# A change to a kernel

A Trainium2 kernel in Tile for eight cores. Each change is traced through the code before it is run; then its result is given, and at the end why.

## The inputs

From the reference program:

~~~python
kernel_name = 'mk_recurrent_d1_jaxref_r4_b42087'
~~~

The reference program's inputs, by name, type and shape, before any split over the cores:

~~~text
L0_attn_hidden_states: bfloat16 [4, 512, 1024]
L0_attn_Wq: bfloat16 [1024, 1024]
L0_attn_Wk: bfloat16 [1024, 1024]
L0_attn_Wv: bfloat16 [1024, 1024]
L0_attn_Wo: bfloat16 [1024, 1024]
L0_ffn_weight: bfloat16 [1024, 1024]
L0_ffn_bias: bfloat16 [1024]
L0_ffn_gate_w: bfloat16 [8, 1024]
L0_ffn_in_channel_scale: bfloat16 [8, 1024]
L0_ffn_out_channel_scale: bfloat16 [8, 1024]
~~~

## The kernel

This version passes the check below.

~~~python
import numpy as np
import ml_dtypes
import concourse.bass as bass
import concourse.tile as tile
from concourse import mybir
from concourse.libnrt import (
    PhysicalAddress,
    get_dma_mask_from_physical,
    logical_to_physical_core_id,
)
BF = mybir.dt.bfloat16
F32 = mybir.dt.float32
ACT = mybir.ActivationFunctionType
ALU = mybir.AluOpType
AX = mybir.AxisListType
POOL = mybir.EngineType.Pool
SP = mybir.EngineType.SP
def input_shard_spec():
    batch = ("core_a", "core_b")
    return {
        "L0_attn_hidden_states": (batch, None, None),
        "L0_attn_Wq": (None, "hbm"),
        "L0_attn_Wk": (None, "hbm"),
        "L0_attn_Wv": (None, "hbm"),
        "L0_attn_Wo": (None, "hbm"),
        "L0_ffn_weight": ("hbm", None),
        "L0_ffn_bias": ("hbm",),
        "L0_ffn_out_channel_scale": (None, "hbm"),
    }
def _tables():
    inv = 1.0 / 10000.0 ** (np.arange(0, 64, 2, dtype=np.float32) / 64)
    ang = np.arange(512, dtype=np.float32)[None, :] * inv[:, None].astype(np.float32)
    cs = np.stack([np.cos(ang), np.sin(ang)], axis=1)
    return np.tile(cs, (4, 1, 1)).astype(ml_dtypes.bfloat16)
def kernel(tc: tile.TileContext, ins: dict, outs: list) -> None:
    nc = tc.nc
    out = outs[0]
    x = ins["L0_attn_hidden_states"]
    cs_dram = nc.inline_tensor(_tables(), name="rot_tables")
    id_dram = nc.inline_tensor(np.eye(128, dtype=ml_dtypes.bfloat16), name="ident128")
    from contextlib import ExitStack
    with ExitStack() as st:
        cst = st.enter_context(tc.sbuf_pool(name="cst", bufs=1))
        wk = st.enter_context(tc.sbuf_pool(name="wk", bufs=2))
        pmm = st.enter_context(tc.psum_pool(name="pmm", bufs=2))
        ps_ = st.enter_context(tc.psum_pool(name="ps", bufs=4))
        pt_ = st.enter_context(tc.psum_pool(name="pt", bufs=2))
        peerT = [cst.tile([128, 4, 128], BF, name=f"peerT{q}") for q in range(4)]
        gath = [cst.tile([128, 8, 512], BF, name=f"gath{q}") for q in range(4)]
        x_sb = [cst.tile([128, 1024], BF, name=f"x{t}") for t in range(4)]
        Wv = cst.tile([128, 8, 512], BF, name="Wv")
        Wq = cst.tile([128, 8, 512], BF, name="Wq")
        Wk = cst.tile([128, 8, 512], BF, name="Wk")
        Wo_own = cst.tile([128, 4, 512], BF, name="Wo_own")
        Wo_peer = cst.tile([128, 4, 512], BF, name="Wo_peer")
        wt = [cst.tile([128, 1024], BF, name=f"wt{i}") for i in range(4)]
        gate = cst.tile([8, 1024], BF, name="gate")
        ics = cst.tile([8, 1024], BF, name="ics")
        ocs = cst.tile([8, 512], BF, name="ocs")
        bias_b = cst.tile([128, 512], BF, name="bias_b")
        cs = cst.tile([128, 2, 512], BF, name="cs")
        ident = cst.tile([128, 128], BF, name="ident")
        for t in range(4):
            nc.sync.dma_start(x_sb[t][:], x[0, t * 128:(t + 1) * 128, :])
        nc.scalar.dma_start(ident[:], id_dram[:, :])
        nc.scalar.dma_start(gate[:], ins["L0_ffn_gate_w"][:, :])
        def wview(w):
            return w[:, :].rearrange("(k p) c -> p k c", p=128)
        for hh in range(2):
            nc.sync.dma_start(Wv[:, hh * 4:hh * 4 + 4, :], wview(ins["L0_attn_Wv"])[:, hh * 4:hh * 4 + 4, :])
        nc.sync.dma_start(Wk[:], wview(ins["L0_attn_Wk"]))
        nc.scalar.dma_start(cs[:], cs_dram[:, :, :])
        nc.sync.dma_start(Wq[:], wview(ins["L0_attn_Wq"]))
        nc.scalar.dma_start(ics[:], ins["L0_ffn_in_channel_scale"][:, :])
        nc.scalar.dma_start(ocs[:], ins["L0_ffn_out_channel_scale"][:, :])
        nc.scalar.dma_start(bias_b[:], ins["L0_ffn_bias"][:].rearrange("(a c) -> a c", a=1).broadcast_to([128, 512]))
        for i in range(4):
            nc.sync.dma_start(wt[i][:], ins["L0_ffn_weight"][i * 128:(i + 1) * 128, :])
        pid = nc.sync.partition_id()
        half = nc.sync.snap(pid % 2)
        wo = ins["L0_attn_Wo"]
        nc.sync.dma_start(Wo_own[:], wo[bass.ds(half * 512, 512), :].rearrange("(k p) c -> p k c", p=128))
        nc.sync.dma_start(Wo_peer[:], wo[bass.ds(512 - half * 512, 512), :].rearrange("(k p) c -> p k c", p=128))
        shared = [t[:] for t in peerT] + [t[:] for t in gath]
        cc = st.enter_context(tc.collective(replica_groups=[list(range(8))], shared_outs=shared, sems=8))
        eps = cst.tile([128, 1], F32, name="eps")
        nc.vector.memset(eps[:], 1e-5)
        vaug = [cst.tile([128, 8, 65], BF, name=f"vaug{t}") for t in range(4)]
        for t in range(4):
            nc.gpsimd.memset(vaug[t][:, :, 64:65], 1.0)
        xnT = cst.tile([128, 8, 512], BF, name="xnT")
        for t in range(4):
            stt = wk.tile([128, 2, 6], F32, name="stt")
            for c in range(2):
                nc.vector.bn_stats(stt[:, c, :], x_sb[t][:, c * 512:(c + 1) * 512])
            mv = wk.tile([128, 2], F32, name="mv")
            nc.vector.bn_aggr(mv[:], stt[:])
            rs = wk.tile([128, 1], F32, name="rs")
            nc.scalar.activation(rs[:], mv[:, 1:2], ACT.Sqrt, bias=eps[:])
            nc.vector.reciprocal(rs[:], rs[:])
            xn = wk.tile([128, 1024], BF, name="xn")
            nc.vector.tensor_scalar(xn[:], x_sb[t][:], mv[:, 0:1], rs[:], op0=ALU.subtract, op1=ALU.mult)
            pst = ps_.tile([128, 8, 128], BF, name="s")
            for k in range(8):
                nc.tensor.transpose(pst[:, k, :], xn[:, k * 128:(k + 1) * 128], ident[:])
            if t % 2 == 0:
                nc.scalar.copy(xnT[:, :, t * 128:(t + 1) * 128], pst[:])
            else:
                nc.vector.tensor_copy(xnT[:, :, t * 128:(t + 1) * 128], pst[:])
        gT = cst.tile([128, 8, 8], BF, name="gT")
        pst = pt_.tile([128, 8, 8], BF, name="t")
        for k in range(8):
            nc.tensor.transpose(pst[:, k, :], gate[:, k * 128:(k + 1) * 128], ident[0:8, 0:8])
        nc.vector.tensor_copy(gT[:], pst[:])
        for t in range(4):
            mm = pmm.tile([128, 512], F32, name="mm")
            for k in range(8):
                nc.tensor.matmul(mm[:], lhsT=xnT[:, k, t * 128:(t + 1) * 128], rhs=Wv[:, k, :], start=(k == 0), stop=(k == 7))
            nc.scalar.copy(vaug[t][:, :, 0:64], mm[:].rearrange("p (h d) -> p h d", d=64))
        lg = pt_.tile([128, 4, 8], F32, name="t")
        for t in range(4):
            for k in range(8):
                nc.tensor.matmul(lg[:, t, :], lhsT=xnT[:, k, t * 128:(t + 1) * 128], rhs=gT[:, k, :], start=(k == 0), stop=(k == 7))
        mx = cst.tile([128, 4], F32, name="mx")
        nc.vector.tensor_reduce(mx[:], lg[:], axis=AX.X, op=ALU.max)
        ex = cst.tile([128, 4, 8], F32, name="ex")
        nc.vector.tensor_tensor(ex[:], lg[:], mx[:].unsqueeze(2).broadcast_to([128, 4, 8]), op=ALU.subtract)
        nc.scalar.activation(ex[:], ex[:], ACT.Exp)
        sm = cst.tile([128, 4], F32, name="sm")
        nc.vector.tensor_reduce(sm[:], ex[:], axis=AX.X, op=ALU.add)
        nc.vector.reciprocal(sm[:], sm[:])
        rt = cst.tile([128, 4, 8], BF, name="rt")
        nc.vector.tensor_tensor(rt[:], ex[:], sm[:].unsqueeze(2).broadcast_to([128, 4, 8]), op=ALU.mult)
        rT = cst.tile([8, 512], BF, name="rT")
        prt = pt_.tile([8, 512], BF, name="t")
        for t in range(4):
            nc.tensor.transpose(prt[:, t * 128:(t + 1) * 128], rt[:, t, :], ident[:])
        nc.vector.tensor_copy(rT[:], prt[:])
        rot = {}
        PT = {}
        def proj(nm, W, g):
            raw = wk.tile([128, 2, 512], BF, name="raw")
            for e in range(2):
                mm = pmm.tile([128, 512], F32, name="mm")
                for k in range(8):
                    nc.tensor.matmul(mm[:], lhsT=W[:, k, g * 256 + e:(g + 1) * 256:2], rhs=xnT[:, k, :], start=(k == 0), stop=(k == 7))
                nc.scalar.copy(raw[:, e, :], mm[:])
            t1 = wk.tile([128, 2, 512], BF, name="t1")
            t2 = wk.tile([128, 2, 512], BF, name="t2")
            nc.vector.tensor_tensor(t1[:], raw[:], cs[:, 0:1, :].broadcast_to([128, 2, 512]), op=ALU.mult)
            nc.vector.tensor_tensor(t2[:], raw[:], cs[:, 1:2, :].broadcast_to([128, 2, 512]), op=ALU.mult)
            r = cst.tile([128, 2, 512], BF, name=f"rot_{nm}{g}")
            for e in range(2):
                nc.vector.tensor_tensor(r[:, e, :], t1[:, e, :], t2[:, 1 - e, :], op=ALU.add)
            rot[nm, g] = r
        def scores(g):
            for kt in range(4):
                N = 512 - kt * 128
                P = cst.tile([128, 4, N], BF, name=f"P{g}{kt}")
                PT[g, kt] = P
                sp = [ps_.tile([128, 512], F32, name="s") for _ in range(4)]
                for e in range(2):
                    for h in range(4):
                        rows = slice(32 * h, 32 * h + 32)
                        nc.tensor.matmul(
                            sp[h][:, 0:N],
                            lhsT=rot["k", g][rows, e, kt * 128:(kt + 1) * 128],
                            rhs=rot["q", g][rows, e, kt * 128:512],
                            start=(e == 0), stop=(e == 1), tile_position=(32 * h, 0),
                        )
                for h in range(4):
                    nc.scalar.activation(P[:, h, :], sp[h][:, 0:N], ACT.Exp, scale=0.125)
                nc.gpsimd.affine_select(
                    P[:, :, 0:128], P[:, :, 0:128], pattern=[[0, 4], [1, 128]],
                    compare_op=ALU.is_ge, fill=0.0, base=0, channel_multiplier=-1,
                )
        for g in range(2):
            proj("k", Wk, g)
            proj("q", Wq, g)
            scores(g)
        wbT = cst.tile([128, 8, 512], BF, name="wbT")
        for i in range(4):
            pst = ps_.tile([128, 8, 128], BF, name="s")
            for k in range(8):
                nc.tensor.transpose(pst[:, k, :], wt[i][:, k * 128:(k + 1) * 128], ident[:])
            nc.scalar.activation(wbT[:, :, i * 128:(i + 1) * 128], pst[:], ACT.Sign)
        xs = cst.tile([128, 8, 512], BF, name="xs")
        for k in range(8):
            pi = ps_.tile([128, 512], F32, name="s")
            nc.tensor.matmul(pi[:], lhsT=ics[:, k * 128:(k + 1) * 128], rhs=rT[:], start=True, stop=True)
            nc.vector.tensor_tensor(xs[:, k, :], pi[:], xnT[:, k, :], op=ALU.mult)
        osc = cst.tile([128, 4, 512], BF, name="osc")
        for t in range(4):
            po = ps_.tile([128, 512], F32, name="s")
            nc.tensor.matmul(po[:], lhsT=rT[:, t * 128:(t + 1) * 128], rhs=ocs[:], start=True, stop=True)
            nc.scalar.copy(osc[:, t, :], po[:])
        zz = {}
        def ffn(t):
            mm = pmm.tile([128, 512], F32, name="mm")
            for k in range(8):
                nc.tensor.matmul(mm[:], lhsT=xs[:, k, t * 128:(t + 1) * 128], rhs=wbT[:, k, :], start=(k == 0), stop=(k == 7))
            u = wk.tile([128, 512], F32, name="u")
            nc.vector.tensor_tensor(u[:], mm[:], osc[:, t, :], op=ALU.mult)
            nc.vector.tensor_tensor(u[:], u[:], bias_b[:], op=ALU.add)
            th = wk.tile([128, 512], F32, name="th")
            nc.scalar.activation(th[:], u[:], ACT.Tanh, scale=0.5)
            z = cst.tile([128, 512], F32, name=f"z{t}")
            nc.vector.scalar_tensor_tensor(z[:], th[:], 1.0, u[:], op0=ALU.add, op1=ALU.mult)
            zz[t] = z
        attT = {}
        def av(t):
            at = wk.tile([128, 8, 64], BF, name="at")
            for g in range(2):
                pa = pt_.tile([128, 4, 65], F32, name="t")
                for h in range(4):
                    for kt in range(t + 1):
                        o = (t - kt) * 128
                        nc.tensor.matmul(pa[:, h, :], lhsT=PT[g, kt][:, h, o:o + 128], rhs=vaug[kt][:, g * 4 + h, :], start=(kt == 0), stop=(kt == t))
                rc = wk.tile([128, 4, 1], F32, name="rc")
                nc.vector.reciprocal(rc[:], pa[:, :, 64:65])
                nc.vector.tensor_tensor(at[:, g * 4:(g + 1) * 4, :], pa[:, :, 0:64], rc[:].broadcast_to([128, 4, 64]), op=ALU.mult)
            aT = cst.tile([128, 4, 128], BF, name=f"aT{t}")
            pst = pt_.tile([128, 4, 128], BF, name="t")
            flat = at[:].rearrange("p h d -> p (h d)")
            for i in range(4):
                nc.tensor.transpose(pst[:, i, :], flat[:, i * 128:(i + 1) * 128], ident[:])
            nc.scalar.copy(aT[:], pst[:])
            attT[t] = aT
            for arm in tc.SwitchCoreId([POOL], n=256):
                n4 = arm.node_id_4
                me = arm.pa.phys
                ph = logical_to_physical_core_id(arm.logical ^ 1, n4)
                tgt = PhysicalAddress.from_phys(ph, node_id=n4)
                mask = get_dma_mask_from_physical(me, ph)
                assert mask == 0xFFFF
                cc.remote_dma(
                    peerT[t][:], aT[:], remote_sem=cc.sems[t],
                    pid=tgt.pnc, routing_id=tgt.rid, dma_engine_mask=mask,
                )
            cc.wait_inc(cc.sems[t], 16, acquire=[peerT[t][:]])
        def oproj(t):
            mm = pmm.tile([128, 512], F32, name="mm")
            for i in range(4):
                nc.tensor.matmul(mm[:], lhsT=attT[t][:, i, :], rhs=Wo_own[:, i, :], start=(i == 0), stop=False)
            for i in range(4):
                nc.tensor.matmul(mm[:], lhsT=peerT[t][:, i, :], rhs=Wo_peer[:, i, :], start=False, stop=(i == 3))
            y = wk.tile([128, 512], F32, name="y")
            nc.vector.scalar_tensor_tensor(y[:], mm[:], 0.5, zz[t][:], op0=ALU.mult, op1=ALU.mult)
            res = cst.tile([128, 512], BF, name=f"res{t}")
            off = nc.vector.snap(nc.vector.partition_id() % 2 * 512) if t == 0 else halfoff[0]
            halfoff[0] = off
            nc.vector.tensor_tensor(res[:], y[:], x_sb[t][:, bass.ds(off, 512)], op=ALU.add)
            for arm in tc.SwitchCoreId([POOL, SP], n=256):
                lg_ = arm.logical
                rank = lg_ % 8
                n4 = arm.node_id_4
                base = lg_ - rank
                me = arm.pa.phys
                ph = logical_to_physical_core_id(base, n4)
                tgt = PhysicalAddress.from_phys(ph, node_id=n4)
                cc.remote_dma(
                    gath[t][:, rank, :], res[:], remote_sem=cc.sems[4 + t],
                    pid=tgt.pnc, routing_id=tgt.rid,
                    dma_engine_mask=get_dma_mask_from_physical(me, ph),
                )
                if rank == 0:
                    total = sum(
                        bin(get_dma_mask_from_physical(logical_to_physical_core_id(base + r, n4), ph)).count("1")
                        for r in range(8)
                    )
                    cc.wait_inc(cc.sems[4 + t], total, acquire=[gath[t][:]])
                    nc.sync.dma_start(
                        out[:, t * 128:(t + 1) * 128, :].rearrange("b p c -> p b c"),
                        gath[t][:].rearrange("p (b h) c -> p b (h c)", b=4),
                    )
        halfoff = [None]
        av(0)
        ffn(0)
        av(1)
        oproj(0)
        ffn(1)
        av(2)
        oproj(1)
        ffn(2)
        av(3)
        oproj(2)
        ffn(3)
        oproj(3)
~~~

## The check

Each version is built for the chip and then run in the instruction-level simulator with its race detector on. The run must end, and the outputs must be finite and agree with the reference within bounds. A version can fail by a data race, a semaphore race, a deadlock, NaN or inf, wrong values, a read of memory that it has not written, or a refusal by the build. The simulator fills memory that was never written with NaN and refuses most reads of bytes that still belong to an earlier tile. Tile gives a tile its slot at its first write; tiles of one tag take their slots in the order in which the code first writes them, while other ready work may be reordered; a deadlock over slots is found when the kernel is built.

## Change 1, to the kernel above

~~~diff
--- before.py
+++ after.py
@@ -1,3 +1,4 @@
+from contextlib import ExitStack
 import numpy as np
 import ml_dtypes
 import concourse.bass as bass
@@ -38,7 +39,6 @@
     x = ins["L0_attn_hidden_states"]
     cs_dram = nc.inline_tensor(_tables(), name="rot_tables")
     id_dram = nc.inline_tensor(np.eye(128, dtype=ml_dtypes.bfloat16), name="ident128")
-    from contextlib import ExitStack
     with ExitStack() as st:
         cst = st.enter_context(tc.sbuf_pool(name="cst", bufs=1))
         wk = st.enter_context(tc.sbuf_pool(name="wk", bufs=2))
@@ -46,7 +46,8 @@
         ps_ = st.enter_context(tc.psum_pool(name="ps", bufs=4))
         pt_ = st.enter_context(tc.psum_pool(name="pt", bufs=2))
         peerT = [cst.tile([128, 4, 128], BF, name=f"peerT{q}") for q in range(4)]
-        gath = [cst.tile([128, 8, 512], BF, name=f"gath{q}") for q in range(4)]
+        pieces = [(0, 0, 512), (1, 0, 512), (2, 0, 512), (3, 0, 256), (3, 256, 256)]
+        gath = [cst.tile([128, 8, n], BF, name=f"gath{i}") for i, (_, _, n) in enumerate(pieces)]
         x_sb = [cst.tile([128, 1024], BF, name=f"x{t}") for t in range(4)]
         Wv = cst.tile([128, 8, 512], BF, name="Wv")
         Wq = cst.tile([128, 8, 512], BF, name="Wq")
@@ -55,145 +56,177 @@
         Wo_peer = cst.tile([128, 4, 512], BF, name="Wo_peer")
         wt = [cst.tile([128, 1024], BF, name=f"wt{i}") for i in range(4)]
         gate = cst.tile([8, 1024], BF, name="gate")
-        ics = cst.tile([8, 1024], BF, name="ics")
-        ocs = cst.tile([8, 512], BF, name="ocs")
+        ics4 = cst.tile([128, 1024], BF, name="ics4")
+        ocs4 = cst.tile([128, 512], BF, name="ocs4")
         bias_b = cst.tile([128, 512], BF, name="bias_b")
         cs = cst.tile([128, 2, 512], BF, name="cs")
         ident = cst.tile([128, 128], BF, name="ident")
+        warm = cst.tile([128, 1], F32, name="warm")
+        nc.vector.memset(warm[:], 0.0)
+        mhalf = cst.tile([128, 1], F32, name="mhalf")
+        nc.vector.memset(mhalf[:], -0.5)
+        nc.scalar.activation(warm[:], warm[:], ACT.Exp)
+        def wview(w):
+            return w[:, :].rearrange("(k p) c -> p k c", p=128)
         for t in range(4):
             nc.sync.dma_start(x_sb[t][:], x[0, t * 128:(t + 1) * 128, :])
         nc.scalar.dma_start(ident[:], id_dram[:, :])
         nc.scalar.dma_start(gate[:], ins["L0_ffn_gate_w"][:, :])
-        def wview(w):
-            return w[:, :].rearrange("(k p) c -> p k c", p=128)
         for hh in range(2):
             nc.sync.dma_start(Wv[:, hh * 4:hh * 4 + 4, :], wview(ins["L0_attn_Wv"])[:, hh * 4:hh * 4 + 4, :])
         nc.sync.dma_start(Wk[:], wview(ins["L0_attn_Wk"]))
-        nc.scalar.dma_start(cs[:], cs_dram[:, :, :])
+        nc.sync.dma_start(cs[:], cs_dram[:, :, :])
         nc.sync.dma_start(Wq[:], wview(ins["L0_attn_Wq"]))
-        nc.scalar.dma_start(ics[:], ins["L0_ffn_in_channel_scale"][:, :])
-        nc.scalar.dma_start(ocs[:], ins["L0_ffn_out_channel_scale"][:, :])
-        nc.scalar.dma_start(bias_b[:], ins["L0_ffn_bias"][:].rearrange("(a c) -> a c", a=1).broadcast_to([128, 512]))
         for i in range(4):
             nc.sync.dma_start(wt[i][:], ins["L0_ffn_weight"][i * 128:(i + 1) * 128, :])
+        for r in range(4):
+            nc.sync.dma_start(ics4[32 * r:32 * r + 8, :], ins["L0_ffn_in_channel_scale"][:, :])
+            nc.sync.dma_start(ocs4[32 * r:32 * r + 8, :], ins["L0_ffn_out_channel_scale"][:, :])
+        nc.sync.dma_start(bias_b[:], ins["L0_ffn_bias"][:].rearrange("(a c) -> a c", a=1).broadcast_to([128, 512]))
         pid = nc.sync.partition_id()
         half = nc.sync.snap(pid % 2)
         wo = ins["L0_attn_Wo"]
         nc.sync.dma_start(Wo_own[:], wo[bass.ds(half * 512, 512), :].rearrange("(k p) c -> p k c", p=128))
         nc.sync.dma_start(Wo_peer[:], wo[bass.ds(512 - half * 512, 512), :].rearrange("(k p) c -> p k c", p=128))
         shared = [t[:] for t in peerT] + [t[:] for t in gath]
-        cc = st.enter_context(tc.collective(replica_groups=[list(range(8))], shared_outs=shared, sems=8))
-        eps = cst.tile([128, 1], F32, name="eps")
-        nc.vector.memset(eps[:], 1e-5)
+        cc = st.enter_context(tc.collective(replica_groups=[list(range(8))], shared_outs=shared, sems=9))
         vaug = [cst.tile([128, 8, 65], BF, name=f"vaug{t}") for t in range(4)]
         for t in range(4):
             nc.gpsimd.memset(vaug[t][:, :, 64:65], 1.0)
+        rtp = cst.tile([128, 4, 4, 32], BF, name="rtp")
+        nc.gpsimd.memset(rtp[:], 0.0)
+        st.enter_context(tc.manual_schedule(engines={mybir.EngineType.PE}))
         xnT = cst.tile([128, 8, 512], BF, name="xnT")
-        for t in range(4):
-            stt = wk.tile([128, 2, 6], F32, name="stt")
-            for c in range(2):
-                nc.vector.bn_stats(stt[:, c, :], x_sb[t][:, c * 512:(c + 1) * 512])
+        xns = {}
+        def norm(t):
             mv = wk.tile([128, 2], F32, name="mv")
-            nc.vector.bn_aggr(mv[:], stt[:])
             rs = wk.tile([128, 1], F32, name="rs")
-            nc.scalar.activation(rs[:], mv[:, 1:2], ACT.Sqrt, bias=eps[:])
-            nc.vector.reciprocal(rs[:], rs[:])
+            if t == 1:
+                junk = wk.tile([128, 1024], BF, name="junk", bufs=1)
+                sm_ = wk.tile([128, 2], F32, name="sm_", bufs=1)
+                nm_ = wk.tile([128, 1], F32, name="nm_", bufs=1)
+                nc.scalar.activation(junk[:], x_sb[t][:], ACT.Copy, accum_out=sm_[:, 0:1])
+                nc.scalar.mul(nm_[:], sm_[:, 0:1], -1.0 / 1024)
+                nc.scalar.activation(junk[:], x_sb[t][:], ACT.Square, bias=nm_[:], accum_out=sm_[:, 1:2])
+                nc.vector.tensor_scalar(mv[:], sm_[:], 1.0 / 1024, None, op0=ALU.mult)
+            else:
+                stt = wk.tile([128, 2, 6], F32, name="stt")
+                for c in range(2):
+                    nc.vector.bn_stats(stt[:, c, :], x_sb[t][:, c * 512:(c + 1) * 512])
+                nc.vector.bn_aggr(mv[:], stt[:])
+            nc.gpsimd.tensor_scalar(mv[:, 1:2], mv[:, 1:2], 1e-5, None, op0=ALU.add)
+            nc.gpsimd.tensor_tensor(rs[:], mv[:, 1:2], mhalf[:], op=ALU.pow)
             xn = wk.tile([128, 1024], BF, name="xn")
             nc.vector.tensor_scalar(xn[:], x_sb[t][:], mv[:, 0:1], rs[:], op0=ALU.subtract, op1=ALU.mult)
+            xns[t] = xn
+        def trans(t):
             pst = ps_.tile([128, 8, 128], BF, name="s")
             for k in range(8):
-                nc.tensor.transpose(pst[:, k, :], xn[:, k * 128:(k + 1) * 128], ident[:])
-            if t % 2 == 0:
+                nc.tensor.transpose(pst[:, k, :], xns[t][:, k * 128:(k + 1) * 128], ident[:])
+            if t < 3:
                 nc.scalar.copy(xnT[:, :, t * 128:(t + 1) * 128], pst[:])
             else:
                 nc.vector.tensor_copy(xnT[:, :, t * 128:(t + 1) * 128], pst[:])
         gT = cst.tile([128, 8, 8], BF, name="gT")
-        pst = pt_.tile([128, 8, 8], BF, name="t")
-        for k in range(8):
-            nc.tensor.transpose(pst[:, k, :], gate[:, k * 128:(k + 1) * 128], ident[0:8, 0:8])
-        nc.vector.tensor_copy(gT[:], pst[:])
-        for t in range(4):
+        def gate_trans():
+            pst = pt_.tile([128, 8, 8], BF, name="t")
+            for k in range(8):
+                nc.tensor.transpose(pst[:, k, :], gate[:, k * 128:(k + 1) * 128], ident[0:8, 0:8])
+            nc.scalar.copy(gT[:], pst[:])
+        def vproj(t, eng):
             mm = pmm.tile([128, 512], F32, name="mm")
             for k in range(8):
                 nc.tensor.matmul(mm[:], lhsT=xnT[:, k, t * 128:(t + 1) * 128], rhs=Wv[:, k, :], start=(k == 0), stop=(k == 7))
-            nc.scalar.copy(vaug[t][:, :, 0:64], mm[:].rearrange("p (h d) -> p h d", d=64))
-        lg = pt_.tile([128, 4, 8], F32, name="t")
-        for t in range(4):
-            for k in range(8):
-                nc.tensor.matmul(lg[:, t, :], lhsT=xnT[:, k, t * 128:(t + 1) * 128], rhs=gT[:, k, :], start=(k == 0), stop=(k == 7))
-        mx = cst.tile([128, 4], F32, name="mx")
-        nc.vector.tensor_reduce(mx[:], lg[:], axis=AX.X, op=ALU.max)
-        ex = cst.tile([128, 4, 8], F32, name="ex")
-        nc.vector.tensor_tensor(ex[:], lg[:], mx[:].unsqueeze(2).broadcast_to([128, 4, 8]), op=ALU.subtract)
-        nc.scalar.activation(ex[:], ex[:], ACT.Exp)
-        sm = cst.tile([128, 4], F32, name="sm")
-        nc.vector.tensor_reduce(sm[:], ex[:], axis=AX.X, op=ALU.add)
-        nc.vector.reciprocal(sm[:], sm[:])
-        rt = cst.tile([128, 4, 8], BF, name="rt")
-        nc.vector.tensor_tensor(rt[:], ex[:], sm[:].unsqueeze(2).broadcast_to([128, 4, 8]), op=ALU.mult)
-        rT = cst.tile([8, 512], BF, name="rT")
-        prt = pt_.tile([8, 512], BF, name="t")
-        for t in range(4):
-            nc.tensor.transpose(prt[:, t * 128:(t + 1) * 128], rt[:, t, :], ident[:])
-        nc.vector.tensor_copy(rT[:], prt[:])
+            src = mm[:].rearrange("p (h d) -> p h d", d=64)
+            if eng == "act":
+                nc.scalar.copy(vaug[t][:, :, 0:64], src)
+            else:
+                nc.vector.tensor_copy(vaug[t][:, :, 0:64], src)
+        rT4 = cst.tile([128, 512], BF, name="rT4")
+        def router_logits():
+            lg = pt_.tile([128, 4, 8], F32, name="t")
+            for t in range(4):
+                for k in range(8):
+                    nc.tensor.matmul(lg[:, t, :], lhsT=xnT[:, k, t * 128:(t + 1) * 128], rhs=gT[:, k, :], start=(k == 0), stop=(k == 7))
+            mx = cst.tile([128, 4], F32, name="mx")
+            nc.vector.tensor_reduce(mx[:], lg[:], axis=AX.X, op=ALU.max)
+            ex = cst.tile([128, 4, 8], F32, name="ex")
+            nc.vector.tensor_tensor(ex[:], lg[:], mx[:].unsqueeze(2).broadcast_to([128, 4, 8]), op=ALU.subtract)
+            nc.scalar.activation(ex[:], ex[:], ACT.Exp)
+            sm = cst.tile([128, 4], F32, name="sm")
+            nc.vector.tensor_reduce(sm[:], ex[:], axis=AX.X, op=ALU.add)
+            nc.vector.reciprocal(sm[:], sm[:])
+            nc.vector.tensor_tensor(ex[:], ex[:], sm[:].unsqueeze(2).broadcast_to([128, 4, 8]), op=ALU.mult)
+            nc.gpsimd.tensor_copy(rtp[:, :, :, 0:8], ex[:].unsqueeze(2).broadcast_to([128, 4, 4, 8]))
+        def router_trans():
+            prt = pt_.tile([128, 512], BF, name="t")
+            for t in range(4):
+                nc.tensor.transpose(prt[:, t * 128:(t + 1) * 128], rtp[:, t, :, :].rearrange("p r e -> p (r e)"), ident[:])
+            nc.vector.tensor_copy(rT4[:], prt[:])
         rot = {}
         PT = {}
-        def proj(nm, W, g):
-            raw = wk.tile([128, 2, 512], BF, name="raw")
+        raws = {}
+        def proj(nm, W, g, e):
+            if e == 0:
+                raws[nm, g] = wk.tile([128, 2, 512], BF, name="raw")
+            raw = raws[nm, g]
+            mm = pmm.tile([128, 512], F32, name="mm")
+            for k in range(8):
+                nc.tensor.matmul(mm[:], lhsT=W[:, k, g * 256 + e:(g + 1) * 256:2], rhs=xnT[:, k, :], start=(k == 0), stop=(k == 7))
+            nc.scalar.copy(raw[:, e, :], mm[:])
+            if e == 1:
+                t1 = wk.tile([128, 2, 512], BF, name="t1")
+                t2 = wk.tile([128, 2, 512], BF, name="t2")
+                nc.vector.tensor_tensor(t1[:], raw[:], cs[:, 0:1, :].broadcast_to([128, 2, 512]), op=ALU.mult)
+                nc.vector.tensor_tensor(t2[:], raw[:], cs[:, 1:2, :].broadcast_to([128, 2, 512]), op=ALU.mult)
+                r = cst.tile([128, 2, 512], BF, name=f"rot_{nm}{g}")
+                for e_ in range(2):
+                    nc.vector.tensor_tensor(r[:, e_, :], t1[:, e_, :], t2[:, 1 - e_, :], op=ALU.add)
+                rot[nm, g] = r
+        def scores(g, kt):
+            N = 512 - kt * 128
+            P = cst.tile([128, 4, N], BF, name=f"P{g}{kt}")
+            PT[g, kt] = P
+            sp = [ps_.tile([128, 512], F32, name="s") for _ in range(4)]
             for e in range(2):
-                mm = pmm.tile([128, 512], F32, name="mm")
-                for k in range(8):
-                    nc.tensor.matmul(mm[:], lhsT=W[:, k, g * 256 + e:(g + 1) * 256:2], rhs=xnT[:, k, :], start=(k == 0), stop=(k == 7))
-                nc.scalar.copy(raw[:, e, :], mm[:])
-            t1 = wk.tile([128, 2, 512], BF, name="t1")
-            t2 = wk.tile([128, 2, 512], BF, name="t2")
-            nc.vector.tensor_tensor(t1[:], raw[:], cs[:, 0:1, :].broadcast_to([128, 2, 512]), op=ALU.mult)
-            nc.vector.tensor_tensor(t2[:], raw[:], cs[:, 1:2, :].broadcast_to([128, 2, 512]), op=ALU.mult)
-            r = cst.tile([128, 2, 512], BF, name=f"rot_{nm}{g}")
-            for e in range(2):
-                nc.vector.tensor_tensor(r[:, e, :], t1[:, e, :], t2[:, 1 - e, :], op=ALU.add)
-            rot[nm, g] = r
-        def scores(g):
-            for kt in range(4):
-                N = 512 - kt * 128
-                P = cst.tile([128, 4, N], BF, name=f"P{g}{kt}")
-                PT[g, kt] = P
-                sp = [ps_.tile([128, 512], F32, name="s") for _ in range(4)]
-                for e in range(2):
-                    for h in range(4):
-                        rows = slice(32 * h, 32 * h + 32)
-                        nc.tensor.matmul(
-                            sp[h][:, 0:N],
-                            lhsT=rot["k", g][rows, e, kt * 128:(kt + 1) * 128],
-                            rhs=rot["q", g][rows, e, kt * 128:512],
-                            start=(e == 0), stop=(e == 1), tile_position=(32 * h, 0),
-                        )
                 for h in range(4):
-                    nc.scalar.activation(P[:, h, :], sp[h][:, 0:N], ACT.Exp, scale=0.125)
-                nc.gpsimd.affine_select(
-                    P[:, :, 0:128], P[:, :, 0:128], pattern=[[0, 4], [1, 128]],
-                    compare_op=ALU.is_ge, fill=0.0, base=0, channel_multiplier=-1,
-                )
-        for g in range(2):
-            proj("k", Wk, g)
-            proj("q", Wq, g)
-            scores(g)
+                    rows = slice(32 * h, 32 * h + 32)
+                    nc.tensor.matmul(
+                        sp[h][:, 0:N],
+                        lhsT=rot["k", g][rows, e, kt * 128:(kt + 1) * 128],
+                        rhs=rot["q", g][rows, e, kt * 128:512],
+                        start=(e == 0), stop=(e == 1), tile_position=(32 * h, 0),
+                    )
+            for h in range(4):
+                nc.scalar.activation(P[:, h, :], sp[h][:, 0:N], ACT.Exp, scale=0.125)
+            nc.gpsimd.affine_select(
+                P[:, :, 0:128], P[:, :, 0:128], pattern=[[0, 4], [1, 128]],
+                compare_op=ALU.is_ge, fill=0.0, base=0, channel_multiplier=-1,
+            )
         wbT = cst.tile([128, 8, 512], BF, name="wbT")
-        for i in range(4):
+        def wtrans(i):
             pst = ps_.tile([128, 8, 128], BF, name="s")
             for k in range(8):
                 nc.tensor.transpose(pst[:, k, :], wt[i][:, k * 128:(k + 1) * 128], ident[:])
             nc.scalar.activation(wbT[:, :, i * 128:(i + 1) * 128], pst[:], ACT.Sign)
         xs = cst.tile([128, 8, 512], BF, name="xs")
-        for k in range(8):
-            pi = ps_.tile([128, 512], F32, name="s")
-            nc.tensor.matmul(pi[:], lhsT=ics[:, k * 128:(k + 1) * 128], rhs=rT[:], start=True, stop=True)
-            nc.vector.tensor_tensor(xs[:, k, :], pi[:], xnT[:, k, :], op=ALU.mult)
+        def in_scale(q):
+            pi = [ps_.tile([128, 512], F32, name="s") for _ in range(4)]
+            for r in range(4):
+                k = q * 4 + r
+                rows = slice(32 * r, 32 * r + 8)
+                nc.tensor.matmul(pi[r][:], lhsT=ics4[rows, k * 128:(k + 1) * 128], rhs=rT4[rows, :], start=True, stop=True, tile_position=(32 * r, 0))
+            for r in range(4):
+                k = q * 4 + r
+                nc.vector.tensor_tensor(xs[:, k, :], pi[r][:], xnT[:, k, :], op=ALU.mult)
         osc = cst.tile([128, 4, 512], BF, name="osc")
-        for t in range(4):
-            po = ps_.tile([128, 512], F32, name="s")
-            nc.tensor.matmul(po[:], lhsT=rT[:, t * 128:(t + 1) * 128], rhs=ocs[:], start=True, stop=True)
-            nc.scalar.copy(osc[:, t, :], po[:])
+        def out_scale():
+            po = [ps_.tile([128, 512], F32, name="s") for _ in range(4)]
+            for t in range(4):
+                rows = slice(32 * t, 32 * t + 8)
+                nc.tensor.matmul(po[t][:], lhsT=rT4[rows, t * 128:(t + 1) * 128], rhs=ocs4[rows, :], start=True, stop=True, tile_position=(32 * t, 0))
+            for t in range(4):
+                nc.scalar.copy(osc[:, t, :], po[t][:])
         zz = {}
         def ffn(t):
             mm = pmm.tile([128, 512], F32, name="mm")
@@ -207,25 +240,28 @@
             z = cst.tile([128, 512], F32, name=f"z{t}")
             nc.vector.scalar_tensor_tensor(z[:], th[:], 1.0, u[:], op0=ALU.add, op1=ALU.mult)
             zz[t] = z
-        attT = {}
-        def av(t):
-            at = wk.tile([128, 8, 64], BF, name="at")
-            for g in range(2):
-                pa = pt_.tile([128, 4, 65], F32, name="t")
-                for h in range(4):
-                    for kt in range(t + 1):
-                        o = (t - kt) * 128
-                        nc.tensor.matmul(pa[:, h, :], lhsT=PT[g, kt][:, h, o:o + 128], rhs=vaug[kt][:, g * 4 + h, :], start=(kt == 0), stop=(kt == t))
-                rc = wk.tile([128, 4, 1], F32, name="rc")
-                nc.vector.reciprocal(rc[:], pa[:, :, 64:65])
-                nc.vector.tensor_tensor(at[:, g * 4:(g + 1) * 4, :], pa[:, :, 0:64], rc[:].broadcast_to([128, 4, 64]), op=ALU.mult)
-            aT = cst.tile([128, 4, 128], BF, name=f"aT{t}")
+        ats = {}
+        aT = [cst.tile([128, 4, 128], BF, name=f"aT{t}") for t in range(4)]
+        rc = cst.tile([128, 4, 8, 1], F32, name="rc")
+        def av(t, g):
+            if t not in ats:
+                ats[t] = cst.tile([128, 8, 64], BF, name=f"at{t}")
+            at = ats[t]
+            pa = pt_.tile([128, 4, 65], F32, name="t")
+            for h in range(4):
+                for kt in range(t + 1):
+                    o = (t - kt) * 128
+                    nc.tensor.matmul(pa[:, h, :], lhsT=PT[g, kt][:, h, o:o + 128], rhs=vaug[kt][:, g * 4 + h, :], start=(kt == 0), stop=(kt == t))
+            r = rc[:, t, g * 4:g * 4 + 4, :]
+            nc.vector.reciprocal(r, pa[:, :, 64:65])
+            nc.vector.tensor_tensor(at[:, g * 4:(g + 1) * 4, :], pa[:, :, 0:64], r.broadcast_to([128, 4, 64]), op=ALU.mult)
+        def at_trans(t):
             pst = pt_.tile([128, 4, 128], BF, name="t")
-            flat = at[:].rearrange("p h d -> p (h d)")
+            flat = ats[t][:].rearrange("p h d -> p (h d)")
             for i in range(4):
                 nc.tensor.transpose(pst[:, i, :], flat[:, i * 128:(i + 1) * 128], ident[:])
-            nc.scalar.copy(aT[:], pst[:])
-            attT[t] = aT
+            nc.scalar.copy(aT[t][:], pst[:])
+        def swap(t):
             for arm in tc.SwitchCoreId([POOL], n=256):
                 n4 = arm.node_id_4
                 me = arm.pa.phys
@@ -234,22 +270,24 @@
                 mask = get_dma_mask_from_physical(me, ph)
                 assert mask == 0xFFFF
                 cc.remote_dma(
-                    peerT[t][:], aT[:], remote_sem=cc.sems[t],
+                    peerT[t][:], aT[t][:], remote_sem=cc.sems[t],
                     pid=tgt.pnc, routing_id=tgt.rid, dma_engine_mask=mask,
                 )
             cc.wait_inc(cc.sems[t], 16, acquire=[peerT[t][:]])
-        def oproj(t):
+        off = nc.vector.snap(nc.vector.partition_id() % 2 * 512)
+        res = [cst.tile([128, n], BF, name=f"res{i}") for i, (_, _, n) in enumerate(pieces)]
+        def oproj(i):
+            t, c0, n = pieces[i]
             mm = pmm.tile([128, 512], F32, name="mm")
-            for i in range(4):
-                nc.tensor.matmul(mm[:], lhsT=attT[t][:, i, :], rhs=Wo_own[:, i, :], start=(i == 0), stop=False)
-            for i in range(4):
-                nc.tensor.matmul(mm[:], lhsT=peerT[t][:, i, :], rhs=Wo_peer[:, i, :], start=False, stop=(i == 3))
+            for k in range(4):
+                nc.tensor.matmul(mm[:, 0:n], lhsT=aT[t][:, k, :], rhs=Wo_own[:, k, c0:c0 + n], start=(k == 0), stop=False)
+            for k in range(4):
+                nc.tensor.matmul(mm[:, 0:n], lhsT=peerT[t][:, k, :], rhs=Wo_peer[:, k, c0:c0 + n], start=False, stop=(k == 3))
             y = wk.tile([128, 512], F32, name="y")
-            nc.vector.scalar_tensor_tensor(y[:], mm[:], 0.5, zz[t][:], op0=ALU.mult, op1=ALU.mult)
-            res = cst.tile([128, 512], BF, name=f"res{t}")
-            off = nc.vector.snap(nc.vector.partition_id() % 2 * 512) if t == 0 else halfoff[0]
-            halfoff[0] = off
-            nc.vector.tensor_tensor(res[:], y[:], x_sb[t][:, bass.ds(off, 512)], op=ALU.add)
+            nc.vector.scalar_tensor_tensor(y[:, 0:n], mm[:, 0:n], 0.5, zz[t][:, c0:c0 + n], op0=ALU.mult, op1=ALU.mult)
+            nc.vector.tensor_tensor(res[i][:], y[:, 0:n], x_sb[t][:, bass.ds(off + c0, n)], op=ALU.add)
+        def send(i):
+            t, c0, n = pieces[i]
             for arm in tc.SwitchCoreId([POOL, SP], n=256):
                 lg_ = arm.logical
                 rank = lg_ % 8
@@ -259,7 +297,7 @@
                 ph = logical_to_physical_core_id(base, n4)
                 tgt = PhysicalAddress.from_phys(ph, node_id=n4)
                 cc.remote_dma(
-                    gath[t][:, rank, :], res[:], remote_sem=cc.sems[4 + t],
+                    gath[i][:, rank, :], res[i][:], remote_sem=cc.sems[4 + i],
                     pid=tgt.pnc, routing_id=tgt.rid,
                     dma_engine_mask=get_dma_mask_from_physical(me, ph),
                 )
@@ -268,21 +306,72 @@
                         bin(get_dma_mask_from_physical(logical_to_physical_core_id(base + r, n4), ph)).count("1")
                         for r in range(8)
                     )
-                    cc.wait_inc(cc.sems[4 + t], total, acquire=[gath[t][:]])
-                    nc.sync.dma_start(
-                        out[:, t * 128:(t + 1) * 128, :].rearrange("b p c -> p b c"),
-                        gath[t][:].rearrange("p (b h) c -> p b (h c)", b=4),
-                    )
-        halfoff = [None]
-        av(0)
+                    cc.wait_inc(cc.sems[4 + i], total, acquire=[gath[i][:]])
+                    if n == 512:
+                        nc.sync.dma_start(
+                            out[:, t * 128:(t + 1) * 128, :].rearrange("b p c -> p b c"),
+                            gath[i][:].rearrange("p (b h) c -> p b (h c)", b=4),
+                        )
+                    else:
+                        for h in range(2):
+                            nc.sync.dma_start(
+                                out[:, t * 128:(t + 1) * 128, h * 512 + c0:h * 512 + c0 + n].rearrange("b p c -> p b c"),
+                                gath[i][:, h:8:2, :],
+                            )
+        for t in range(4):
+            norm(t)
+        trans(0)
+        gate_trans()
+        trans(1)
+        vproj(0, "act")
+        trans(2)
+        vproj(1, "act")
+        trans(3)
+        router_logits()
+        proj("k", Wk, 0, 0)
+        proj("k", Wk, 0, 1)
+        router_trans()
+        proj("q", Wq, 0, 0)
+        proj("q", Wq, 0, 1)
+        wtrans(0)
+        wtrans(1)
+        in_scale(0)
+        proj("k", Wk, 1, 0)
+        scores(0, 0)
+        proj("k", Wk, 1, 1)
+        scores(0, 1)
+        proj("q", Wq, 1, 0)
+        scores(0, 2)
+        proj("q", Wq, 1, 1)
+        scores(0, 3)
+        vproj(2, "dve")
+        wtrans(2)
+        wtrans(3)
+        scores(1, 0)
+        vproj(3, "dve")
+        in_scale(1)
+        av(0, 0)
+        scores(1, 1)
+        av(1, 0)
+        av(2, 0)
         ffn(0)
-        av(1)
-        oproj(0)
+        scores(1, 2)
+        av(3, 0)
+        av(0, 1)
+        out_scale()
         ffn(1)
-        av(2)
-        oproj(1)
+        scores(1, 3)
+        at_trans(0)
+        av(1, 1)
+        at_trans(1)
+        av(2, 1)
+        at_trans(2)
         ffn(2)
-        av(3)
-        oproj(2)
+        av(3, 1)
+        at_trans(3)
+        for t in range(4):
+            swap(t)
         ffn(3)
-        oproj(3)
+        for i in range(5):
+            oproj(i)
+            send(i)
~~~

### Trace

**Step 1: hunks in order.**
- The import of `ExitStack` moves to file level.
- `pieces` has five entries. `gath` becomes three `[128,8,512]` and two `[128,8,256]` tiles.
- `ics`, `ocs` become `ics4`, `ocs4` on 128 partitions, loaded at rows 32r to 32r+7.
- `warm` and `mhalf` are new. `cs`, scales and bias load from `nc.sync`. `sems=9`; `eps` goes; `rtp` is new.
- PE gets `manual_schedule`.
- The norm, transposes, V projection, router, `wtrans`, `in_scale`, `out_scale` become functions; `proj` and `scores`, already functions, are split by `e` and `kt`. `rT` becomes `rT4`.
- `av` is split by `g`. `at` moves to `cst`, and `rc` becomes one tile. `swap`, `oproj(i)`, `send(i)` are separate.
- The tail is a new hand-written call order.

**Step 2: gather pieces and semaphores.** Is any index out of range? `cc.sems[4 + i]` reaches 8 for i = 4, and `sems=9` covers 0 to 8. Swaps use 0 to 3. Each piece has its own semaphore, so no wait mixes increments. For i = 4: t=3, c0=256, n=256; `gath[4][:, h:8:2, :]` gives ranks h, h+2, h+4, h+6, that is `[128,4,256]`, matching `out[..., h*512+256 : h*512+512]` rearranged to p b c. `res[4]` is `[128,256]`, and `x_sb` is read at `off + 256`, at most 768+256=1024. Consistent.

**Step 3: space.** The total comes near the limit, so it is added up in bytes per partition. In `cst`: peerT 4096, gath 32768, x 8192, Wq/Wk/Wv 24576, Wo 8192, wt 8192, gate 2048, ics4 2048, ocs4 1024, bias 1024, cs 2048, ident 256, vaug 4160, rtp 1024, xnT 8192, rT4 1024, gT and ex 256, rot 8192, P 20480, wbT 8192, xs 8192, osc 4096, z 8192, at 4096, aT 4096, rc 128, res 4096. That is 178880. In `wk`: xn, raw, t1, t2, u, th, y at two slots of 2048 each, 28672, and junk 2048, so 30720. Small tiles and rounding add about 500. The sum is near 210100. The Trainium skill's SBUF page gives about 208 KiB usable, 212992 bytes. It fits by some 2.8 KB.

**Step 4: norm and `xn` slots.** Four `norm` calls precede `trans(0)`, and `xn` has two slots. Can `norm(2)` block for ever? Its `xn` waits for the release by `trans(0)`, whose PE transposes need only `xns[0]`, `ident` and an "s" bank. PE order begins with `trans(0)`, and its evacuation is on ScalarE. Nothing there needs `norm(2)`. No cycle. For t=1, `mv` becomes sum/1024 and the centred square sum/1024, which are mean and variance. `rs` is (var+1e-5)^-0.5 using `mhalf`, written by memset. GpSimd touches only SBUF here.

**Step 5: router.** `rtp` is zeroed whole, then columns 0 to 7 of each 32-group get `ex`. The transpose of `[128,128]` puts expert e at rows 32r+e, so `rT4[32r:32r+8]` holds the router in every r. `in_scale` reads rows 32r to 32r+7 of `ics4` and `rT4`, all written; rows 8 to 31 of `ics4` are not read. Different row tiles write different `pi[r]`, one bank each, as the PSUM page requires of row tiles.

**Step 6: PSUM slots.** Pools take 2+4+2 = 8 banks. "s" goes trans ×4, wtrans ×2, in_scale(0) ×4, scores ×4 and so on; each use is evacuated by ScalarE or VectorE without needing a later PE instruction. "raw" holds k0, q0, then k1 and q1; k1 takes a slot after rot_k0's products, which need nothing later. No hold on PE is seen.

**Step 7: attention order.** `av(0,0)` needs `PT[0,0]` and `vaug[0]`. `av(2,0)` needs kt 0 to 2 of g=0 and `vaug[2]`, from `vproj(2,...)`, earlier. `av(3,0)` needs `vaug[3]`, from `vproj(3,...)`, earlier. `av(0,1)` follows `scores(1,0)`; `av(1,1)` follows `scores(1,1)`; `av(2,1)` follows `scores(1,2)`; `av(3,1)` follows `scores(1,3)`. Each producer precedes its reader.

**Step 8: inputs of `ffn(0)`.** The function reads `xs`, `wbT`, `osc`, `bias_b`. Is each written before the call?
- `xs` blocks 0 to 3 come from `in_scale(0)`, 4 to 7 from `in_scale(1)`; both calls stand above `ffn(0)`.
- `wbT` columns come from `wtrans(0..3)`, all above.
- `bias_b` is loaded at the start.
- `osc` is written by `nc.scalar.copy(osc[:, t, :], po[t][:])` in `out_scale()` alone. The tail reads:

`av(2, 0)`, `ffn(0)`, `scores(1, 2)`, `av(3, 0)`, `av(0, 1)`, `out_scale()`, `ffn(1)`.

So `ffn(0)` issues `nc.vector.tensor_tensor(u[:], mm[:], osc[:, t, :], op=ALU.mult)` with t = 0 before any write of `osc` exists in the code.

**Step 9: can anything rescue that read?** Dependencies are taken from the accesses in code order. When this read is recorded, `osc` has no earlier writer, so it gets no read-after-write edge. The later `out_scale()` write is recorded as following the read. Reordering of ready work cannot put the write in front; if anything, the write-after-read edge keeps it behind. Nor is there a memset of `osc`, while `rtp` does have one. In the former version the `osc` loop stood above every `ffn` call.

At the read, `osc` has had no first write and so no slot. The bytes are either never written, NaN in the simulator, or another tile's. The same tool might reject the access at build, but in either form the fault is a read of an unwritten tile.

**Step 10: remaining places.** `ffn(1)` to `ffn(3)` come after `out_scale()`, so t = 1 to 3 read written rows. All four `swap` calls follow their `at_trans`, and `oproj` follows all swaps. `zz[3]` is set by `ffn(3)` before `oproj(3)` and `oproj(4)`. These close.

**Step 11: weighing.** One fault stands: `ffn(0)` consumes `osc[:, 0, :]` before `out_scale()` fills it. It occurs on every schedule. NaN in `u`, `z0` and the first output rows would only follow from it, so the read itself is met first. The forecast is a read of memory never written, with a refusal by the build as the smaller possibility.

Verdict before the run: it reads memory that it has not written, or goes out of bounds (chance of passing: 3 in 100).

### Result

The version read memory that it had not written, or went out of bounds.

~~~text
concourse.bass_interp.WorkerFailure: Worker process crashed during simulation: 1 (exit code 1), 2 (exit code 1), 3 (exit code 1), 4 (exit code 1), 5 (exit code 1), 6 (exit code 1), 7 (exit code 1), 8 (exit code 1)
Worker 1 raised RuntimeError: Attempt to read data for sbuf tensor osc_190 (id: 46) accessed memory that's uninitialized
(The other workers' errors are in this exception's `raised`, and on stderr.)
~~~

## Trying a fix

Steps 8 and 9 found it: `osc_190` is the `osc` tile, read uninitialized by `ffn(0)` before `out_scale()`. Worker 1 prints the error; all eight crash. The order needs `out_scale()` above `ffn(0)`, where `rT4` and `ocs4` are already written.

~~~diff
--- before.py
+++ after.py
@@ -355,9 +355,9 @@
         av(1, 0)
         av(2, 0)
+        out_scale()
         ffn(0)
         scores(1, 2)
         av(3, 0)
         av(0, 1)
-        out_scale()
         ffn(1)
         scores(1, 3)
~~~

All four blocks of `osc` are now recorded as written before `ffn(0)` reads block 0. The four `po` tiles take the "s" slots after `scores(1, 1)`, and ScalarE frees those and the `po` tiles without a later PE instruction. No tile or byte is added. The risk left is a second fault in the parts the simulation had not reached, such as the swaps, the split last piece or the final sends. Chance of passing: 90 in 100.

The patched version passed the check.

The pass confirms that the order of `out_scale()` and `ffn(0)` was the fault in the check; the patched version was not run on a chip. The patch cures it by putting the writer above the read. `ffn(0)` reads only block 0 of `osc`; the other three blocks move up with it because `out_scale()` writes all four. It gives up the change's later place for the `out_scale()` matmuls on PE. Moving `ffn(0)` below `out_scale()` would also put the write first, but was not run.

## Why change 1 failed

The deciding rule is that a read waits only for writes issued above it in the code, and that a read of unwritten memory can fail the check. The first half is Tile's tracking of accesses; the second is the check's statement. In the first kernel the loop that filled `osc` stood above every `ffn` call. On a chip, by the code, leftover bytes would scale `u` and reach output rows 0 to 127 through `zz[0]`.

The trace in hindsight. Steps 8 and 9 decided the case, and both hold: one lists what the call reads, the other asks whether reordering could rescue the read. Step 3's sums recount to 178880 and 30720 bytes. Step 9 left open that the tool "might reject the access at build", and Step 11 kept that as the smaller possibility; the build went through and the simulator refused the read. Step 11's count of one fault is borne out by the pass of the patched version, which differs only in the place of `out_scale()`.

To carry over. When straight-line code becomes functions called in a hand-written order, list for each call the tiles it reads and find the call that writes each one above it. Tile orders a read only behind writes that the code has already issued.
